# A change to a kernel

A Trainium2 kernel in Tile for eight cores. Each change is traced through the code before it is run; then its result is given, and at the end why.

## The inputs

From the reference program:

~~~python
kernel_name = 'mk_prb_d1_jaxref_r4_e2b38f'
~~~

The reference program's inputs, by name, type and shape, before any split over the cores:

~~~text
L0_attn_hidden_states: bfloat16 [2, 4096, 512]
L0_attn_Wq: bfloat16 [512, 512]
L0_attn_Wk: bfloat16 [512, 512]
L0_attn_Wv: bfloat16 [512, 512]
L0_attn_Wb: bfloat16 [512, 16]
L0_attn_o_norm_weight: bfloat16 [32]
L0_attn_Wo: bfloat16 [512, 512]
L0_ffn_gate_w: bfloat16 [512, 1536]
L0_ffn_up_w: bfloat16 [512, 1536]
L0_ffn_down_w: bfloat16 [1536, 512]
L0_ffn_gate_scale: bfloat16 [1536]
L0_ffn_up_scale: bfloat16 [1536]
L0_ffn_down_scale: bfloat16 [512]
~~~

## The kernel

This version passes the check below.

~~~python
from itertools import islice
from concourse import mybir
import concourse.bass as bass
from concourse.masks import make_identity
from concourse.kernels.custom_comms.mesh import tile_mesh_allgather_device
from concourse.kernels.custom_comms.operand import get_peer_info
from concourse.libnrt import PhysicalAddress, logical_to_physical_core_id
BF = mybir.dt.bfloat16
F32 = mybir.dt.float32
I32 = mybir.dt.int32
I16 = mybir.dt.int16
ALU = mybir.AluOpType
ACTF = mybir.ActivationFunctionType
AX = mybir.AxisListType
MESH = ("core_a", "core_b", "hbm")
GROUPS = [list(range(8))]
def input_shard_spec():
    return {
        "L0_attn_hidden_states": (None, MESH, None),
        "L0_ffn_gate_w": (MESH, None),
        "L0_ffn_up_w": (MESH, None),
        "L0_ffn_down_w": (None, MESH),
        "L0_ffn_down_scale": (MESH,),
    }
def bc(ap, axis, n):
    a = ap.unsqueeze(axis)
    shape = list(a.shape)
    shape[axis] = n
    return a.to_broadcast(shape)
class Meter:
    def __init__(self, engine, fixed, rate):
        self.engine, self.fixed, self.rate, self.busy = engine, fixed, rate, 0.0
    def cost(self, out):
        n = 1
        for d in out.shape[1:]:
            n *= d
        return self.fixed + n / self.rate
    def __getattr__(self, name):
        op = getattr(self.engine, name)
        def call(*args, **kw):
            out = kw["out"] if "out" in kw else args[0]
            self.busy += self.cost(out if kw.get("in_") is None else kw["in_"])
            return op(*args, **kw)
        return call
def rsqrt(vec, eng, pool, x, n, tag):
    kind = tag if tag == "ln" else ""
    y = pool.tile([128, n], F32, name=f"{tag}_y", tag=f"rs_y{kind}", bufs=1)
    t = pool.tile([128, n], F32, name=f"{tag}_t", tag=f"rs_t{kind}", bufs=1)
    h = pool.tile([128, n], F32, name=f"{tag}_h", tag=f"rs_h{kind}", bufs=1)
    vec.tensor_single_scalar(out=t[:].bitcast(I32), in_=x[:].bitcast(I32), scalar=1, op=ALU.logical_shift_right)
    vec.tensor_scalar(out=y[:].bitcast(I32), in0=t[:].bitcast(I32), scalar1=-1.0, scalar2=float(0x5F3759DF), op0=ALU.mult, op1=ALU.add)
    eng.tensor_scalar(out=h[:], in0=x[:], scalar1=-0.5, scalar2=None, op0=ALU.mult)
    for _ in range(2):
        eng.tensor_tensor(out=t[:], in0=y[:], in1=y[:], op=ALU.mult)
        eng.tensor_tensor(out=t[:], in0=t[:], in1=h[:], op=ALU.mult)
        eng.tensor_scalar(out=t[:], in0=t[:], scalar1=1.5, scalar2=None, op0=ALU.add)
        eng.tensor_tensor(out=y[:], in0=y[:], in1=t[:], op=ALU.mult)
    return y
def kernel(tc, ins, outs):
    nc = tc.nc
    out = outs[0]
    pid = nc.vector.partition_id()
    x_in = ins["L0_attn_hidden_states"]
    PE = nc.tensor
    E = mybir.EngineType
    Q = [slice(32 * q, 32 * q + 32) for q in range(4)]
    H = [slice(0, 64), slice(64, 128)]
    mine = [nc.dram_tensor(f"ffn_mine{i}", [98304], BF) for i in range(2)]
    wall = [nc.dram_tensor(f"ffn_all{i}", [8 * 98304], BF) for i in range(2)]
    land = [nc.dram_tensor(f"land{t}", [8, 128, 512], BF).rearrange("r p n -> p r n") for t in range(4)]
    const = tc.sbuf_pool(name="const", bufs=1)
    sm = tc.sbuf_pool(name="small", bufs=2)
    work = tc.sbuf_pool(name="work", bufs=3)
    big = tc.sbuf_pool(name="bigp", bufs=1)
    ppb = tc.psum_pool(name="ppb", bufs=2)
    pps = tc.psum_pool(name="pps", bufs=3)
    with const as const, sm as sm, work as work, big as big, ppb as ppb, pps as pps:
        def t4(name):
            return big.tile([128, 2048], BF, name=name, tag="t4", bufs=9)
        def nt(name):
            return big.tile([128, 4096], BF, name=name, tag="nt", bufs=4)
        def w1(name):
            return work.tile([128, 1024], BF, name=name, tag="w1", bufs=5)
        def psum2(name):
            return pps.tile([128, 2, 512], F32, name=name, tag="ps")
        vec, act = Meter(nc.vector, 0.06, 960), Meter(nc.scalar, 0.05, 1200)
        def evac(out, in_):
            top = max(vec.busy, act.busy)
            for m in (vec, act):
                m.busy = max(m.busy, top - 3.0)
            if vec.busy + vec.cost(out) < act.busy + act.cost(out):
                vec.tensor_copy(out, in_)
            else:
                act.copy(out, in_)
        xe = nt("xe")
        xs = [xe[:, t * 512:t * 512 + 512] for t in range(8)]
        Wkq = nt("wkq")
        Wv_ = t4("wv")
        W = {"k": Wkq[:, 0:2048], "q": Wkq[:, 2048:4096], "v": Wv_[:]}
        wb = const.tile([128, 4, 16], BF, name="wb")
        def load_w(nm):
            nc.sync.dma_start(out=W[nm].rearrange("p (k n) -> p k n", k=4),
                              in_=ins["L0_attn_W" + nm].rearrange("(k p) n -> p k n", p=128))
        for t in range(4):
            nc.sync.dma_start(out=xs[t], in_=x_in[0, t * 128:t * 128 + 128, :])
        load_w("k")
        nc.sync.dma_start(out=wb[:], in_=ins["L0_attn_Wb"].rearrange("(k p) n -> p k n", p=128))
        load_w("q")
        load_w("v")
        for t in range(4):
            nc.sync.dma_start(out=xs[4 + t], in_=x_in[1, t * 128:t * 128 + 128, :])
        fuse0 = const.tile([128, 12, 512], BF, name="fuse0")
        gsh, ush, dsh = (fuse0[:, 4 * i:4 * i + 4].rearrange("p a b -> p (a b)") for i in range(3))
        dsc = sm.tile([128, 64], BF, name="dsc", bufs=1)
        warm = const.tile([128, 512], BF, name="warm")
        vec.memset(warm[:], 0.0)
        act.activation(warm[:, 0:1], warm[:, 0:1], ACTF.Silu)
        wps = psum2("wps")[:, 0]
        for i in range(16):
            PE.matmul(wps, warm[:, 0:128], warm[:], start=True, stop=True)
        ident = const.tile([128, 128], BF, name="ident")
        make_identity(nc, ident[:])
        i32t = const.tile([128, 32], BF, name="i32t")
        i64t = const.tile([128, 64], BF, name="i64t")
        mlow = const.tile([128, 64], BF, name="mlow")
        mupp = const.tile([128, 64], BF, name="mupp")
        minc = const.tile([128, 64], BF, name="minc")
        for t, val, cmp, step, mult in ((mlow, -1.0, ALU.is_gt, -1, 1), (mupp, -1.0, ALU.is_gt, 1, -1), (minc, 1.0, ALU.is_ge, 1, -1)):
            nc.gpsimd.memset(t[:], val)
            for c in range(2):
                nc.gpsimd.affine_select(out=t[H[c], :], in_=t[H[c], :], compare_op=cmp, fill=0.0, base=0,
                                        pattern=[[step, 64]], channel_multiplier=mult)
        with nc.allow_non_contiguous_dma(reason="column shards"):
            nc.gpsimd.dma_start(out=gsh[:, 0:768], in_=ins["L0_ffn_gate_w"].rearrange("i (h n) -> (i h) n", h=2))
            nc.gpsimd.dma_start(out=ush[:, 0:768], in_=ins["L0_ffn_up_w"].rearrange("i (h n) -> (i h) n", h=2))
            nc.gpsimd.dma_start(out=dsh[:, 0:768].rearrange("p (k n) -> p k n", k=12),
                                in_=ins["L0_ffn_down_w"].rearrange("(k p) n -> p k n", p=128))
            nc.gpsimd.dma_start(out=dsc[:], in_=ins["L0_ffn_down_scale"][:].partition_broadcast(128))
        ind = const.tile([128, 4], BF, name="ind")
        ind32 = const.tile([128, 4], BF, name="ind32")
        vec.memset(ind[:], 0.0)
        vec.memset(ind32[:], 0.0)
        for q in range(4):
            vec.memset(ind[Q[q], q:q + 1], 1.0)
            vec.memset(ind32[Q[q], q:q + 1], 1.0 / 32)
        xnT = const.tile([128, 4, 8, 128], BF, name="xnT")
        def norm(b):
            mv = sm.tile([128, 4, 2], F32, name="mv")
            for t in range(4):
                st = sm.tile([128, 6], F32, name="st")
                vec.bn_stats(out=st[:], in_=xs[b * 4 + t])
                vec.bn_aggr(out=mv[:, t, :], in_=st[:])
            ve = sm.tile([128, 4], F32, name="ve")
            vec.tensor_scalar(out=ve[:], in0=mv[:, :, 1], scalar1=1e-5, scalar2=None, op0=ALU.add)
            rstd = rsqrt(vec, nc.gpsimd if b else vec, sm, ve, 4, "ln")
            for t in range(4):
                ps = ppb.tile([128, 4, 128], BF, name="pT", tag="pb")
                xn = w1("xn")
                vec.tensor_scalar(out=xn[:, 0:512], in0=xs[b * 4 + t], scalar1=mv[:, t, 0:1], scalar2=rstd[:, t:t + 1],
                                        op0=ALU.subtract, op1=ALU.mult)
                for k in range(4):
                    PE.transpose(ps[:, k], xn[:, k * 128:k * 128 + 128], ident[:])
                if b == 0:
                    for _ in range(3):
                        PE.matmul(wps, warm[:, 0:128], warm[:], start=True, stop=True)
                cp = act.copy if t % 2 else vec.tensor_copy
                cp(xnT[:, :, b * 4 + t, :], ps[:])
                yield
        wg = const.tile([128, 4, 1536], BF, name="wg")
        wu = const.tile([128, 4, 1536], BF, name="wu")
        wo = const.tile([128, 4, 512], BF, name="wo")
        onw = const.tile([128, 1], BF, name="onw")
        onwf = const.tile([128, 1], F32, name="onwf")
        wd = const.tile([128, 8, 12, 64], BF, name="wd")
        gsc = const.tile([128, 12], BF, name="gsc")
        usc = const.tile([128, 12], BF, name="usc")
        gscf = const.tile([128, 12], F32, name="gscf")
        uscf = const.tile([128, 12], F32, name="uscf")
        def weights():
            for sh in (gsh, ush, dsh):
                qm = t4("qm")
                src, e, m = sh[:, 0:768], sh[:, 1024:1792], qm[:].bitcast(F32)[:, 0:768]
                vec.tensor_single_scalar(out=e.bitcast(I16), in_=src.bitcast(I16), scalar=0x7F80, op=ALU.bitwise_and)
                vec.tensor_scalar(out=m, in0=e, scalar1=2.0 ** -6, scalar2=1.5 * 2.0 ** 20, op0=ALU.max, op1=ALU.mult)
                qs_ = t4("qsum")
                s = qs_[:].bitcast(F32)[:, 0:768]
                nc.gpsimd.tensor_tensor(out=s, in0=m, in1=src, op=ALU.add)
                nc.gpsimd.tensor_tensor(out=src, in0=s, in1=m, op=ALU.subtract)
            dv = dsh[:, 0:768].rearrange("p (k n) -> p k n", k=12)
            nc.gpsimd.tensor_tensor(out=dv, in0=dv, in1=bc(dsc[:], 1, 12), op=ALU.mult)
            for sh, d in ((gsh, mine[0]), (ush, mine[1])):
                nc.gpsimd.dma_start(out=d[:].rearrange("(p f) -> p f", p=128), in_=sh[:, 0:768])
            with tc.collective(replica_groups=GROUPS, shared_outs=[wall[0][:], wall[1][:], wd[:]], sems=3) as cc:
                for sem, full, dst, src, pat in ((cc.sems[0], wall[0][:], wall[0][:], mine[0][:], "R c -> S (R c)"),
                                                 (cc.sems[1], wall[1][:], wall[1][:], mine[1][:], "R c -> S (R c)"),
                                                 (cc.sems[2], wd[:], wd[:].rearrange("p r k n -> p r (k n)"), dsh[:, 0:768], "R p f -> S p R f")):
                    inc = cc.remote_dma_broadcast_einops(dst, src, remote_sem=sem, repeat=pat)
                    cc.wait_inc(sem, inc, acquire=[full])
            for w, d in ((wg, wall[0]), (wu, wall[1])):
                nc.sync.dma_start(out=w[:], in_=d[:].rearrange("(k p n) -> p k n", k=4, p=128))
        def scales():
            nc.sync.dma_start(out=wo[:], in_=ins["L0_attn_Wo"].rearrange("(k p) n -> p k n", p=128))
            for q in range(4):
                nc.sync.dma_start(out=onw[Q[q], :], in_=ins["L0_attn_o_norm_weight"][:].unsqueeze(1))
            with nc.allow_non_contiguous_dma(reason="per-channel scales"):
                nc.sync.dma_start(out=gsc[:], in_=ins["L0_ffn_gate_scale"].rearrange("(m p) -> p m", p=128))
                nc.sync.dma_start(out=usc[:], in_=ins["L0_ffn_up_scale"].rearrange("(m p) -> p m", p=128))
            vec.tensor_copy(gscf[:], gsc[:])
            vec.tensor_copy(uscf[:], usc[:])
            vec.tensor_copy(onwf[:], onw[:])
            vec.tensor_scalar(out=wo[:], in0=wo[:], scalar1=onwf[:], scalar2=None, op0=ALU.mult)
        FU = [[fuse0[:, m] for m in range(12)], []]
        def ffn_gate_up(m, b):
            pg = ppb.tile([128, 512], F32, name="pg", tag="pb")
            for k in range(4):
                PE.matmul(pg[:], wg[:, k, m * 128:m * 128 + 128], xnT[:, k, b * 4:b * 4 + 4, :], start=k == 0, stop=k == 3)
            sg = work.tile([128, 512], BF, name="sg", bufs=2)
            act.activation(sg[:], pg[:], ACTF.Silu, scale=gscf[:, m:m + 1])
            yield
            pu = ppb.tile([128, 512], F32, name="pu", tag="pb")
            for k in range(4):
                PE.matmul(pu[:], wu[:, k, m * 128:m * 128 + 128], xnT[:, k, b * 4:b * 4 + 4, :], start=k == 0, stop=k == 3)
            vec.scalar_tensor_tensor(out=FU[b][m], in0=pu[:], scalar=uscf[:, m:m + 1], in1=sg[:],
                                           op0=ALU.mult, op1=ALU.mult)
            yield
        send = const.tile([128, 2, 4, 64], BF, name="send")
        ST = [{}, {}]
        qe = const.tile([128, 128], F32, name="qeps")
        def proj(b):
            S = ST[b]
            KQ = big.tile([128, 4, 4, 2, 128], BF, name="KQ", tag="kq", bufs=2)
            K4 = big.tile([128, 4, 16, 32], BF, name="K4", tag="k4", bufs=2)
            X = [big.tile([128, 2, 16, 96], BF, name="X", tag="x6", bufs=4) for _ in range(2)]
            S.update(KQ=KQ, K4=K4, X=X)
            ZE = big.tile([128, 9, 4, 64], BF, name="ZE", tag="ZE", bufs=2)
            S["ZE"] = ZE
            nc.gpsimd.memset(ZE[:, 1:9, :, 0:32], 0.0)
            nc.gpsimd.memset(ZE[:, 0, :, 32:64], 0.0)
            nc.gpsimd.tensor_copy(ZE[:, 0, :, 0:32], bc(i32t[:], 1, 4))
            pz = ppb.tile([128, 4, 16], F32, name="pz", tag="pb")
            for t in range(4):
                for k in range(4):
                    PE.matmul(pz[:, t, :], xnT[:, k, b * 4 + t, :], wb[:, k, :], start=k == 0, stop=k == 3)
            th = sm.tile([128, 64], F32, name="th")
            act.activation(th[:], pz[:].rearrange("p t h -> p (t h)"), ACTF.Tanh, scale=0.5)
            sx = sm.tile([128, 128], F32, name="sx")
            vec.tensor_scalar(out=sx[:, 64:128], in0=th[:], scalar1=0.5, scalar2=0.5, op0=ALU.mult, op1=ALU.add)
            kraw = []
            for t in range(4):
                if b == 0:
                    if t % 2 == 0:
                        pk2 = psum2("pk")
                    pk = pk2[:, t % 2]
                else:
                    pk = ppb.tile([128, 512], F32, name="pk", tag="pb")[:]
                for k in range(4):
                    PE.matmul(pk, xnT[:, k, b * 4 + t, :], W["k"][:, k * 512:k * 512 + 512], start=k == 0, stop=k == 3)
                ks = w1("ks")
                act.activation(ks[:, 0:512], pk, ACTF.Square)
                if b:
                    if t % 2 == 0:
                        kr = w1("kr")
                    act.copy(kr[:, t % 2 * 512:t % 2 * 512 + 512], pk)
                    pk = kr[:, t % 2 * 512:t % 2 * 512 + 512]
                vec.tensor_reduce(out=sx[:, t * 16:t * 16 + 16], in_=ks[:, 0:512].rearrange("p (h d) -> p h d", d=32), axis=AX.X, op=ALU.add)
                kraw.append(pk)
                yield
            vec.tensor_scalar(out=sx[:, 0:64], in0=sx[:, 0:64], scalar1=1e-24, scalar2=None, op0=ALU.max)
            rs = rsqrt(vec, nc.gpsimd if b else vec, sm, sx, 128, "kb")
            sqb = sm.tile([128, 64], F32, name="sqb")
            ksc = sm.tile([128, 64], F32, name="ksc")
            vec.tensor_tensor(out=sqb[:], in0=sx[:, 64:128], in1=rs[:, 64:128], op=ALU.mult)
            vec.tensor_tensor(out=ksc[:], in0=sqb[:], in1=rs[:, 0:64], op=ALU.mult)
            def scale_k(t):
                vec.tensor_tensor(out=K4[:, t], in0=kraw[t].rearrange("p (h d) -> p h d", d=32),
                                  in1=bc(ksc[:, t * 16:t * 16 + 16], 2, 32), op=ALU.mult)
                if t % 2:
                    nc.gpsimd.tensor_copy(X[t // 2][:, :, :, 0:32], K4[:, t - 1:t + 1])
            if b == 0:
                for t in range(4):
                    scale_k(t)
            for g in range(4):
                pq = ppb.tile([128, 512], F32, name="pq", tag="pb")
                for k in range(4):
                    PE.matmul(pq[:], W["q"][:, k * 512 + g * 128:k * 512 + g * 128 + 128], xnT[:, k, b * 4:b * 4 + 4, :], start=k == 0, stop=k == 3)
                (evac if b else act.copy)(KQ[:, :, g, :, 64:128], pq[:].rearrange("p (t c i) -> p t c i", t=4, c=2))
                if b:
                    scale_k(g)
                yield
            V = t4("V")
            Vv = V[:].rearrange("p (t h i) -> p t h i", t=4, h=16)
            S["V"] = Vv
            for t in range(4):
                pv = ppb.tile([128, 512], F32, name="pv", tag="pb")
                for k in range(4):
                    PE.matmul(pv[:], xnT[:, k, b * 4 + t, :], W["v"][:, k * 512:k * 512 + 512], start=k == 0, stop=k == 3)
                vr = w1("vr")
                act.activation(vr[:, 0:512], pv[:], ACTF.Silu)
                vec.tensor_tensor(out=Vv[:, t], in0=vr[:, 0:512].rearrange("p (h d) -> p h d", d=32),
                                        in1=bc(sqb[:, t * 16:t * 16 + 16], 2, 32), op=ALU.mult)
                yield
            for t in range(4):
                ps = ppb.tile([128, 4, 128], BF, name="pT", tag="pb")
                for g in range(4):
                    PE.transpose(ps[:, g, :], K4[:, t, g * 4:g * 4 + 4].rearrange("p h d -> p (h d)"), ident[:])
                evac(KQ[:, t, :, :, 0:64], ps[:].rearrange("p g (c i) -> p g c i", c=2))
            yield
            qs = t4("qs")
            qsv = qs[:].rearrange("p (a c i) -> p a c i", a=16, c=2)
            KQa = KQ[:].rearrange("p t g c x -> p (t g) c x")
            nc.gpsimd.tensor_tensor(out=qsv, in0=KQa[:, :, :, 64:128], in1=KQa[:, :, :, 64:128], op=ALU.mult)
            yield
            pqs = ppb.tile([128, 16, 4], F32, name="pqs", tag="pb")
            for tg in range(16):
                PE.matmul(pqs[:, tg, :], qs[:, tg * 128:tg * 128 + 128], ind[:], start=True, stop=True)
            vec.tensor_scalar(out=qe[:, b * 64:b * 64 + 64], in0=pqs[:].rearrange("p a q -> p (a q)"), scalar1=1e-24, scalar2=32.0 * 1e-5, op0=ALU.max, op1=ALU.mult)
        def op64(lhsT, rhs, out, flip, acc=None):
            for sh in range(2):
                p = psum2("p64")
                if acc is not None:
                    for r in range(2):
                        for c in range(2):
                            PE.matmul(p[H[r], c].rearrange("p (s i) -> p s i", i=64), i64t[H[c], :], acc[H[c], r, sh * 8:sh * 8 + 8], start=True, stop=False)
                for s_ in range(8):
                    for r in range(2):
                        for c in range(2):
                            o = p[H[r], c] if flip else p[H[c], r]
                            PE.matmul(o[:, s_ * 64:s_ * 64 + 64], lhsT[H[c], r, sh * 8 + s_], rhs[H[c], r, sh * 8 + s_],
                                      start=acc is None, stop=acc is None or s_ == 7)
                evac(out[:, :, sh * 8:sh * 8 + 8], p[:].rearrange("p r (s i) -> p r s i", i=64))
                yield 0.65
        def op128(lhsT, rhs, out):
            for sq in range(4):
                p = psum2("p128")
                pv = p[:].rearrange("p c (s w i) -> p c s w i", s=4, w=2)
                for r in range(2):
                    for c in range(2):
                        PE.matmul(pv[H[r], c, :, 1], i64t[H[c], :], rhs[H[c], r, sq * 4:sq * 4 + 4, 1], start=True, stop=False, skip_group_check=True)
                for s_ in range(4):
                    for r in range(2):
                        for c in range(2):
                            PE.matmul(pv[H[r], c, s_], lhsT[H[c], r, sq * 4 + s_], rhs[H[c], r, sq * 4 + s_], start=False, stop=s_ == 3, skip_group_check=True)
                evac(out[:, :, sq * 4:sq * 4 + 4].rearrange("p r s w i -> p r (s w i)"), p[:])
                yield 0.15
        def stream(b, th):
            S = ST[b]
            KQ, K4, X, Vv, ZE = S["KQ"], S["K4"], S["X"][th], S["V"], S["ZE"]
            def m4(name):
                return t4(name)[:].rearrange("p (u s i) -> p u s i", u=2, s=16)
            def n8(name):
                return nt(name)[:].rearrange("p (u s w i) -> p u s w i", u=2, s=16, w=2)
            Ar, N0, M0 = m4("Ar"), m4("N0"), m4("M0")
            for u in range(2):
                for t in range(2):
                    p = psum2("pal")
                    pv = p[:].rearrange("p j (g w i) -> p j g w i", g=4, w=2)
                    for g in range(4):
                        for c in range(2):
                            for j in range(2):
                                q = Q[2 * u + j]
                                PE.matmul(pv[H[c], j, g], KQ[q, 2 * th + t, g, c, 0:64], KQ[q, 2 * th + t, g, c, :], start=True, stop=True)
                    av = Ar[:, u].rearrange("p (j t g) i -> p j t g i", j=2, t=2)
                    act.copy(av[:, :, t], pv[:, :, :, 0])
                    xv = X[:, t].rearrange("p (g u j) x -> p u j g x", u=2, j=2)
                    xl_ = xv[:, u, :, :, 32:96]
                    mi = minc[:].unsqueeze(1).unsqueeze(1).to_broadcast([128, 2, 4, 64])
                    if t:
                        vec.tensor_tensor(out=xl_, in0=pv[:, :, :, 1], in1=mi, op=ALU.mult)
                    else:
                        act.copy(xl_, pv[:, :, :, 1])
                        nc.gpsimd.tensor_tensor(out=xl_, in0=xl_, in1=mi, op=ALU.mult)
                    if t == 0:
                        yield 0.6
                vec.tensor_tensor(out=N0[:, u], in0=Ar[:, u], in1=bc(mlow[:], 1, 16), op=ALU.mult)
                vec.tensor_tensor(out=M0[:, u], in0=Ar[:, u], in1=bc(mupp[:], 1, 16), op=ALU.mult)
                yield 0.6
            NT1 = n8("NT1"); M2 = m4("M2")
            yield from op64(N0, M0, M2, True)
            for sq in range(4):
                p = psum2("p128")
                pv = p[:].rearrange("p c (s w i) -> p c s w i", s=4, w=2)
                for r in range(2):
                    for c in range(2):
                        PE.matmul(pv[H[r], c, :, 1], i64t[H[c], :], N0[H[c], r, sq * 4:sq * 4 + 4], start=True, stop=False, skip_group_check=True)
                        PE.matmul(pv[H[r], c, :, 1], i64t[H[c], :], bc(i64t[H[c], :], 1, 4), start=False, stop=False, skip_group_check=True)
                for s_ in range(4):
                    for r in range(2):
                        for c in range(2):
                            PE.matmul(pv[H[r], c, s_, 0], M0[H[c], r, sq * 4 + s_], N0[H[c], r, sq * 4 + s_], start=False, stop=s_ == 3, skip_group_check=True)
                evac(NT1[:, :, sq * 4:sq * 4 + 4].rearrange("p r s w i -> p r (s w i)"), p[:])
                yield 0.15
            NT2 = n8("NT2"); M4 = m4("M4")
            yield from op64(NT1[:, :, :, 0], M2, M4, True)
            yield from op128(M2, NT1, NT2)
            NT3 = n8("NT3"); M8 = m4("M8")
            yield from op64(NT2[:, :, :, 0], M4, M8, True)
            yield from op128(M4, NT2, NT3)
            M16 = m4("M16"); T = m4("T")
            yield from op64(NT3[:, :, :, 0], M8, M16, True)
            yield from op64(M8, NT3[:, :, :, 1], T, True, acc=NT3[:, :, :, 1])
            for sh in range(2):
                p = psum2("pt4")
                for s_ in range(8):
                    for r in range(2):
                        for c in range(2):
                            PE.matmul(p[H[c], r, s_ * 64:s_ * 64 + 64], M16[H[c], r, sh * 8 + s_], T[H[c], r, sh * 8 + s_], start=True, stop=True)
                tv = T[:, :, sh * 8:sh * 8 + 8]
                vec.tensor_tensor(out=tv, in0=p[:].rearrange("p r (s i) -> p r s i", i=64), in1=tv, op=ALU.add)
                yield 0.75
            W32 = t4("W32")[:, 0:1024].rearrange("p (u s i) -> p u s i", u=2, s=16)
            for src, last in ((T, False), (W32, True)):
                p = psum2("p32")
                for s_ in range(16):
                    for r in range(2):
                        for c in range(2):
                            PE.matmul(p[H[c], r, s_ * 32:s_ * 32 + 32], M16[H[c], r, s_], src[H[c], r, s_, 0:32], start=True, stop=True)
                pv = p[:].rearrange("p r (s i) -> p r s i", i=32)
                if last:
                    vec.tensor_tensor(out=T[:, :, :, 0:32], in0=pv, in1=T[:, :, :, 0:32], op=ALU.add)
                else:
                    evac(W32, pv)
                yield 1.4
            for t in range(2):
                for hh in range(2):
                    p = psum2("pzg")
                    for k in range(4):
                        for j in range(2):
                            h = hh * 8 + j * 4 + k
                            g, hq = h // 4, h % 4
                            for c in range(2):
                                PE.matmul(p[H[c], j, k * 96:k * 96 + 96], T[H[c], hq // 2, (hq % 2) * 8 + t * 4 + g], X[H[c], t, h], start=True, stop=True)
                    evac(X[:, t, hh * 8:hh * 8 + 8].rearrange("p (j k) x -> p j (k x)", j=2), p[:, :, 0:384])
                    yield 0.65
            p = psum2("pe")
            for t in range(2):
                for g in range(4):
                    for hq in range(4):
                        h = g * 4 + hq
                        for c in range(2):
                            PE.matmul(p[Q[hq], c, (t * 4 + g) * 32:(t * 4 + g) * 32 + 32], X[H[c], t, h, 0:32], Vv[H[c], 2 * th + t, h], start=True, stop=True)
            for c in range(2):
                n0 = 1 + 4 * th + c
                evac(ZE[:, n0:n0 + 3:2, :, 32:64], p[:, c, 0:256].rearrange("p (t g i) -> p t g i", t=2, g=4))
            yield 1.7
            for t in range(2):
                p = psum2("pf")
                pv = p[:, :, 0:384].rearrange("p c (g x) -> p c g x", g=4)
                for g in range(4):
                    for hq in range(4):
                        h = g * 4 + hq
                        for c in range(2):
                            PE.matmul(pv[Q[hq], c, g], K4[H[c], 2 * th + t, h], X[H[c], t, h], start=True, stop=True)
                kv = KQ[:, 2 * th + t].rearrange("p g c x -> p c g x")
                vec.tensor_tensor(out=kv[:, :, :, 0:32], in0=i32t[:].unsqueeze(1).unsqueeze(1).to_broadcast([128, 2, 4, 32]), in1=pv[:, :, :, 0:32], op=ALU.subtract)
                vec.tensor_tensor(out=kv[:, :, :, 64:128], in0=kv[:, :, :, 64:128], in1=pv[:, :, :, 32:96], op=ALU.subtract)
                yield 0.75
            if th == 0:
                S["HO"] = t4("HO")[:].rearrange("p (t g c i) -> p t g c i", t=4, g=4, c=2)
            HO = S["HO"]
            p = psum2("po2")
            for t in range(2):
                for g in range(4):
                    for hq in range(4):
                        h = g * 4 + hq
                        for c in range(2):
                            PE.matmul(p[Q[hq], c, (t * 4 + g) * 64:(t * 4 + g) * 64 + 64], Vv[H[c], 2 * th + t, h], X[H[c], t, h, 32:96], start=True, stop=True)
            evac(HO[:, 2 * th:2 * th + 2].rearrange("p t g c i -> p c (t g) i"), p[:].rearrange("p c (a i) -> p c a i", i=64))
            yield 1.7
        def late(b, th):
            S = ST[b]
            KQ, ZE, HO = S["KQ"], S["ZE"], S["HO"]
            for n in range(4 * th, 4 * th + 4):
                t, c = n // 2, n % 2
                p = psum2("psn")
                pv = p[:, 0, 0:256].rearrange("p (g x) -> p g x", g=4)
                for g in range(4):
                    for hq in range(4):
                        PE.matmul(pv[Q[hq], g], KQ[Q[hq], t, g, c, 0:32], ZE[Q[hq], n, g, :], start=True, stop=True)
                vec.tensor_tensor(out=ZE[:, n + 1], in0=pv, in1=ZE[:, n + 1], op=ALU.add)
                yield
            if th == 0:
                return
            pt = sm.tile([128, 128], BF, name="pt")
            ptt = sm.tile([128, 128], BF, name="ptt")
            vec.tensor_copy(pt[:].rearrange("p (g i) -> p g i", g=4), ZE[:, 8, :, 0:32])
            vec.transpose(out=ptt[:], in_=pt[:])
            vec.tensor_copy(send[:, b, :, 0:32], ptt[:].rearrange("p (g i) -> p g i", g=4))
            vec.tensor_copy(send[:, b, :, 32:64], ZE[:, 8, :, 32:64])
            yield
        def late2(b, t2):
            S = ST[b]
            KQ, ZE, HO = S["KQ"], S["ZE"], S["HO"]
            if t2 == 0:
                S["QE"] = t4("QE")[:].rearrange("p (t g c i) -> p t g c i", t=4, g=4, c=2)
            QE = S["QE"]
            for half in (0, 32):
                p = psum2("pqe")
                pv = p[:].rearrange("p t (c g i) -> p t c g i", c=2, g=4)
                for t in range(2):
                    for c in range(2):
                        for g in range(4):
                            for hq in range(4):
                                PE.matmul(pv[Q[hq], t, c, g], ZE[Q[hq], (2 * t2 + t) * 2 + c, g, half:half + 32], KQ[Q[hq], 2 * t2 + t, g, c, 64:128], start=True, stop=True)
                for t in range(2):
                    if half == 0:
                        evac(QE[:, 2 * t2 + t].rearrange("p g c i -> p c g i"), pv[:, t])
                    else:
                        ho = HO[:, 2 * t2 + t].rearrange("p g c i -> p c g i")
                        vec.tensor_tensor(out=ho, in0=pv[:, t], in1=ho, op=ALU.add)
                yield 1.2
        def seq(*gens):
            for g_ in gens:
                yield from g_
        def ffn(b, wait=0):
            for _ in range(wait):
                yield
            for m in range(12):
                if b and m % 6 == 0:
                    fz = big.tile([128, 6, 512], BF, name="fuse1", tag="x6", bufs=4)
                    FU[1] += [fz[:, i] for i in range(6)]
                yield from ffn_gate_up(m, b)
        XL, YX, SSEL = [], [], []
        def xload(b):
            xl = t4("xl")[:].rearrange("p (t n) -> p t n", t=4)
            nc.sync.dma_start(out=xl, in_=x_in[b].rearrange("(t p) n -> p t n", p=128))
            XL.append(xl)
        def exchange(b):
            allz = big.tile([128, 8, 4, 64], BF, name="allz", tag="k4", bufs=2)
            ST[b]["az"] = allz
            tile_mesh_allgather_device(tc, allz[:].rearrange("p r g s -> p r (g s)"), send[:, b].rearrange("p g s -> p (g s)"),
                                       "R p f -> S p R f", replica_groups=GROUPS)
            yield
        def prefix(b):
            az = ST[b]["az"]
            sall_ = w1("sall")
            sall = sall_[:].rearrange("p (r g i) -> p r g i", r=8, g=4)
            nc.gpsimd.memset(sall[:, 0], 0.0)
            vec.tensor_copy(sall[:, 1], az[:, 0, :, 32:64])
            for j in range(1, 7):
                p = psum2("pj")
                pj = p[:, 0, 0:128].rearrange("p (g i) -> p g i", g=4)
                for g in range(4):
                    for hq in range(4):
                        PE.matmul(pj[Q[hq], g, :], az[Q[hq], j, g, 0:32], sall[Q[hq], j, g, :], start=True, stop=True)
                vec.tensor_tensor(out=sall[:, j + 1], in0=pj, in1=az[:, j, :, 32:64], op=ALU.add)
                yield
            ssel = const.tile([128, 4, 32], BF, name=f"ssel{b}")
            vec.tensor_copy(ssel[:].rearrange("p g i -> p (g i)"), sall_[:][:, bass.ds(pid * 128, 128)])
            SSEL.append(ssel)
            yield
        def attn_out(b):
            S = ST[b]
            OTv = t4("OT")[:].rearrange("p (t g n) -> p t g n", t=4, g=4)
            S["OT"] = OTv
            QEv = S["QE"].rearrange("p t g c i -> p t g (c i)")
            HOv = S["HO"].rearrange("p t g c i -> p t g (c i)")
            osq = t4("osq")[:].rearrange("p (t g n) -> p t g n", t=4, g=4)
            pgs = []
            for g2 in range(2):
                p = psum2("pot")
                pv = p[:].rearrange("p j (t n) -> p j t n", t=4)
                for j in range(2):
                    g = 2 * g2 + j
                    PE.matmul(pv[:, j], ident[:], HOv[:, :, g], start=True, stop=False, skip_group_check=True)
                    for hq in range(4):
                        PE.matmul(pv[Q[hq], j], SSEL[b][Q[hq], g, :], QEv[Q[hq], :, g], start=False, stop=True, skip_group_check=True)
                pg = pv.rearrange("p j t n -> p t j n")
                act.activation(osq[:, :, 2 * g2:2 * g2 + 2], pg, ACTF.Square)
                if b == 0:
                    evac(OTv[:, :, 2 * g2:2 * g2 + 2], pg)
                pgs.append(pg)
                yield
            pos = psum2("pos")
            for t in range(4):
                for g in range(4):
                    PE.matmul(pos[:, 0, (t * 4 + g) * 4:(t * 4 + g) * 4 + 4], osq[:, t, g], ind32[:], start=True, stop=True)
            if b:
                for g2 in range(2):
                    act.copy(OTv[:, :, 2 * g2:2 * g2 + 2], pgs[g2])
            r2 = sm.tile([128, 64], F32, name="r2")
            vec.tensor_tensor(out=r2[:], in0=pos[:, 0, 0:64], in1=qe[:, b * 64:b * 64 + 64], op=ALU.add)
            rr = rsqrt(vec, vec if b else nc.gpsimd, sm, r2, 64, "ro")
            rb = t4("rb")[:].rearrange("p (a i) -> p a i", i=32)
            for t2 in range(2):
                vec.tensor_copy(rb[:, t2 * 32:t2 * 32 + 32], bc(rr[:, t2 * 32:t2 * 32 + 32], 2, 32))
            yield
            for t2 in range(2):
                p = psum2("pbr")
                for j in range(2):
                    for g in range(4):
                        a0 = ((2 * t2 + j) * 4 + g) * 4
                        PE.matmul(p[:, j, g * 128:g * 128 + 128], rb[:, a0:a0 + 4, :].rearrange("p a i -> p (a i)"), ident[:], start=True, stop=True)
                ov = OTv[:, 2 * t2:2 * t2 + 2].rearrange("p t g n -> p (t g n)")
                vec.tensor_tensor(out=ov, in0=p[:].rearrange("p j n -> p (j n)"), in1=ov, op=ALU.mult)
                yield
        def down(b, t, py, last):
            for m in range(12):
                PE.matmul(py[:].rearrange("p (r n) -> p r n", r=8), FU[b][m][:, t * 128:t * 128 + 128], wd[:, :, m], start=m == 0, stop=last and m == 11)
                if m % 4 == 3:
                    yield
        def mix(b, t, py, first):
            for g in range(4):
                PE.matmul(py[:], ST[b]["OT"][:, t, g], wo[:, g, :], start=first and g == 0, stop=g == 3)
        def tiles0():
            for t in range(4):
                py = ppb.tile([128, 512], F32, name="py", tag="pb")
                yield from down(0, t, py, False)
                mix(0, t, py, False)
                vec.tensor_tensor(out=XL[0][:, t], in0=py[:], in1=XL[0][:, t], op=ALU.add)
                yield
        def down1(n):
            xload(1)
            yx = t4("yx")[:].bitcast(F32).rearrange("p (t n) -> p t n", t=2)
            YX.append(yx)
            for t in range(n):
                py = ppb.tile([128, 512], F32, name="py", tag="pb")
                yield from down(1, t, py, True)
                vec.tensor_tensor(out=yx[:, t], in0=py[:], in1=XL[1][:, t], op=ALU.add)
        def tile1(t, n):
            py = ppb.tile([128, 512], F32, name="pw", tag="pb")
            if t >= n:
                for _ in down(1, t, py, False):
                    pass
            mix(1, t, py, t < n)
            vec.tensor_tensor(out=XL[1][:, t], in0=py[:], in1=YX[0][:, t] if t < n else XL[1][:, t], op=ALU.add)
        fill, owed = [], [0.0]
        def pump(k):
            owed[0] += k
            while owed[0] >= 1:
                owed[0] -= 1
                while fill and next(fill[0], "end") == "end":
                    fill.pop(0)
        def step(f):
            f()
            yield
        def turns(g_, f):
            for _ in g_:
                yield
                next(f)
                yield
        def rest(chain, per):
            for _ in chain:
                pump(per)
        p0, p1 = proj(0), proj(1)
        with tc.manual_schedule(engines={E.PE, E.DVE, E.Activation}):
            for _ in norm(0):
                pass
            for q in range(4):
                vec.tensor_copy(i32t[Q[q], :], ident[Q[q], Q[q]])
            for c in range(2):
                vec.tensor_copy(i64t[H[c], :], ident[H[c], H[c]])
            weights()
            for _ in range(14):
                next(p0)
        with tc.manual_schedule(engines={E.PE}):
            f0 = ffn(0)
            fill += [norm(1), islice(p1, 9), step(scales), turns(islice(p1, 4), f0), p0, islice(f0, 2), p1, f0, ffn(1)]
            lanes = [[stream(0, 0), stream(1, 0)], [stream(0, 1), stream(1, 1)]]
            chain, due, n = [], 0.0, 0
            def follow():
                while chain:
                    w = next(chain[0], "end")
                    if w != "end":
                        return w or 0.2
                    chain.pop(0)
                return 0
            while lanes[1]:
                for i, lane in enumerate(lanes):
                    if not lane or i and n < 19:
                        continue
                    w = next(lane[0], None)
                    if w is None:
                        lane.pop(0)
                        b = 1 - len(lane)
                        chain += [late(b, i), late2(b, 0)] if i == 0 else [late(b, 1)]
                        if i and b == 0:
                            chain += [exchange(0), late2(0, 1), prefix(0), attn_out(0)]
                        continue
                    pump(w * (2.2 if n < 19 else 0.58 if lanes[0] else 0.9))
                    due += 0.6
                    if due >= 1:
                        due -= 1
                        pump(0.4 * follow())
                n += 1
            xload(0)
            late_fill = [tiles0()]
            while chain:
                if len(chain) == 1:
                    fill += late_fill
                    late_fill = []
                follow()
                pump(1)
            for _ in exchange(1):
                pass
            fill.append(down1(2))
            rest(late2(1, 1), 0.5)
            rest(prefix(1), 1)
            last = attn_out(1)
            for _ in range(2):
                next(last)
                pump(1)
            next(last)
            while fill:
                pump(1)
            for _ in last:
                pass
            for t in range(4):
                tile1(t, 2)
        for t in range(4):
            land.append(nt("land")[:].rearrange("p (r n) -> p r n", r=8))
        with tc.collective(replica_groups=GROUPS, shared_outs=land, sems=8) as cc:
            for arm in tc.SwitchCoreId([E.Pool, E.SP], n=128):
                r = arm.logical % 8
                core = [PhysicalAddress.from_phys(logical_to_physical_core_id(arm.logical - r + k), node_id=arm.node_id_4) for k in range(8)]
                if r:
                    info = get_peer_info(arm.pa, core[0])
                    for t in range(8):
                        cc.remote_dma(land[t][:, r], XL[t // 4][:, t % 4], remote_sem=cc.sems[t], pid=info.peer_pid, routing_id=info.peer_routing_id,
                                      dma_engine_mask=info.peer_dma_mask)
                else:
                    total = sum(get_peer_info(core[k], core[0]).peer_dma_mask.bit_count() for k in range(1, 8))
                    cc.wait_entry_barrier(synchronizes=land)
                    for t in range(8):
                        cc.wait_inc(cc.sems[t], total, acquire=[land[t]])
                    for t in range(8):
                        b, n0 = t // 4, (t % 4) * 128
                        nc.sync.dma_start(out=out[b, n0:n0 + 128, :], in_=XL[t // 4][:, t % 4])
                        ov = out[b].rearrange("(r q p) d -> q p r d", r=8, q=4)
                        nc.sync.dma_start(out=ov[t % 4, :, 1:8], in_=land[t][:, 1:8])
~~~

## The check

Each version is built for the chip and then run in the instruction-level simulator with its race detector on. The run must end, and the outputs must be finite and agree with the reference within bounds. A version can fail by a data race, a semaphore race, a deadlock, NaN or inf, wrong values, a read of memory that it has not written, or a refusal by the build. The simulator fills memory that was never written with NaN and refuses most reads of bytes that still belong to an earlier tile. Tile gives a tile its slot at its first write; tiles of one tag take their slots in the order in which the code first writes them, while other ready work may be reordered; a deadlock over slots is found when the kernel is built.

## Change 1, to the kernel above

~~~diff
--- before.py
+++ after.py
@@ -364,16 +364,14 @@
                     xv = X[:, t].rearrange("p (g u j) x -> p u j g x", u=2, j=2)
                     xl_ = xv[:, u, :, :, 32:96]
                     mi = minc[:].unsqueeze(1).unsqueeze(1).to_broadcast([128, 2, 4, 64])
-                    if t:
-                        vec.tensor_tensor(out=xl_, in0=pv[:, :, :, 1], in1=mi, op=ALU.mult)
-                    else:
+                    if t == 0:
                         act.copy(xl_, pv[:, :, :, 1])
                         nc.gpsimd.tensor_tensor(out=xl_, in0=xl_, in1=mi, op=ALU.mult)
-                    if t == 0:
-                        yield 0.6
+                        yield 0.4
                 vec.tensor_tensor(out=N0[:, u], in0=Ar[:, u], in1=bc(mlow[:], 1, 16), op=ALU.mult)
                 vec.tensor_tensor(out=M0[:, u], in0=Ar[:, u], in1=bc(mupp[:], 1, 16), op=ALU.mult)
-                yield 0.6
+                vec.tensor_tensor(out=xl_, in0=pv[:, :, :, 1], in1=mi, op=ALU.mult)
+                yield 0.4 if u == 0 else 1.4
             NT1 = n8("NT1"); M2 = m4("M2")
             yield from op64(N0, M0, M2, True)
             for sq in range(4):
@@ -407,19 +405,21 @@
                 tv = T[:, :, sh * 8:sh * 8 + 8]
                 vec.tensor_tensor(out=tv, in0=p[:].rearrange("p r (s i) -> p r s i", i=64), in1=tv, op=ALU.add)
                 yield 0.75
-            W32 = t4("W32")[:, 0:1024].rearrange("p (u s i) -> p u s i", u=2, s=16)
+            W32 = w1("W32")[:].rearrange("p (u s i) -> p u s i", u=2, s=16)
             for src, last in ((T, False), (W32, True)):
-                p = psum2("p32")
-                for s_ in range(16):
-                    for r in range(2):
-                        for c in range(2):
-                            PE.matmul(p[H[c], r, s_ * 32:s_ * 32 + 32], M16[H[c], r, s_], src[H[c], r, s_, 0:32], start=True, stop=True)
-                pv = p[:].rearrange("p r (s i) -> p r s i", i=32)
-                if last:
-                    vec.tensor_tensor(out=T[:, :, :, 0:32], in0=pv, in1=T[:, :, :, 0:32], op=ALU.add)
-                else:
-                    evac(W32, pv)
-                yield 1.4
+                for sh in range(2):
+                    p = psum2("p32")
+                    ss = slice(sh * 8, sh * 8 + 8)
+                    for s_ in range(8):
+                        for r in range(2):
+                            for c in range(2):
+                                PE.matmul(p[H[c], r, s_ * 32:s_ * 32 + 32], M16[H[c], r, sh * 8 + s_], src[H[c], r, sh * 8 + s_, 0:32], start=True, stop=True)
+                    pv = p[:, :, 0:256].rearrange("p r (s i) -> p r s i", i=32)
+                    if last:
+                        vec.tensor_tensor(out=T[:, :, ss, 0:32], in0=pv, in1=T[:, :, ss, 0:32], op=ALU.add)
+                    else:
+                        evac(W32[:, :, ss], pv)
+                    yield 0.7
             for t in range(2):
                 for hh in range(2):
                     p = psum2("pzg")
~~~

### Trace

1. The diff in order.
 (a) `stream`, u/t loop: the masked write of `xl_` for t=1 moves from before `N0`/`M0` to after them. It touches `p` (tag "ps", 2 banks), `X[:, t]` and `minc`.
 (b) Yield weights in that loop go from 0.6 four times to 0.4, 0.4, 0.4, 1.4. These feed `pump`.
 (c) `W32` moves from tag "t4" (9 slots) to tag "w1" (5 slots, 1024 bf16).
 (d) Each `p32` pass splits into two halves of 8 `s_`, each with its own `psum2` and a yield of 0.7. A stream's yields go from 38 to 40.

2. Hunk (a): which `pv` and `xl_` does the moved line see? After the inner loop, Python keeps the names from t=1, so `pv` is the second `pal` tile and `xl_` is `X[:, 1]` viewed at the current u. The t=0 half is still copied by `act.copy` and masked on GpSimd from SBUF, so GpSimd touches no PSUM. Shapes agree: `pv[:, :, :, 1]` is [128,2,4,64], as are `mi` and `xl_`. The VectorE op has one PSUM input and one SBUF input, which the Trainium skill allows, since it bars only a second PSUM tensor. Every `xl_` block is written once for each (u,t), before `pzg` reads it.

3. Does the longer hold on `p` stall the 3 "ps" slots? No yield lies between the t=1 matmuls and the moved op, so no other `psum2` is created in between. `N0` and `M0` read `Ar[:, u]`, whose t=1 part `act.copy` fills from the same `p`. ScalarE and VectorE both read these banks; the tile tracker orders same-bank pairs from different engines. This closes.

4. Hunk (d), indices. sh=0, s_=0 reads `M16[...,0]` and `src[...,0,0:32]` and writes columns 0:32. s_=7 writes 224:256. sh=1, s_=7 reads index 15. The evacuated slice `p[:, :, 0:256]` is [128,2,8,32], exactly the written columns, and `H[c]` over both c covers all 128 partitions. `W32[:, :, ss]` and `T[:, :, ss, 0:32]` have the same shape. The view of 1024 as u=2, s=16 gives i=32.

5. Does pass 2 change `T` before something needs the old value? Pass 1 reads all of `T[...,0:32]` in both halves first. Pass 2 multiplies `W32`, not `T`, and each half adds only to its own `ss`. Half 1 therefore reads old `T[8:16]`. The sum is the same as before. Each of the matmuls carries `start=True` with nothing accumulated over it, so cleared bits in the bank cost nothing.

6. "w1" slots: can `W32` starve? Other users are `xn`, `ks`, `kr`, `vr` and `sall`. Pump total after n=18: weights 2.6+1.3+0.6+1.3+0.6+1.3+0.15 = 7.85, times 2.2 = 17.27. W32 of stream(0,0) comes at n=28. Lane 0 steps 19–27 add 4.55 and lane 1 steps 0–8 add 4.35; times 0.58 that is 5.16, giving 22.4 units. Fill order is norm(1) 4, p1 9, scales 1, turns 8. V's last `vr` is unit 19, so every `kr`, `ks` and `vr` is already in program order before it. Later, `sall` overlaps at most the W32 tiles of two lanes: 3 of 5. This closes.

7. Does stream(1,0) start before p1 fills `ST[1]`? It now starts at n=41 (40 yields, pop at n=40). By n=39 the pump is 17.27+0.58·(14.85+8.15) = 30.6. p1's last pieces are units 25 and 26. This closes with margin.

8. "t4" with the shifted lanes. Live per stream: steps 1–3 Ar,N0,M0; 4–9 N0,M0,M2; 10–23 two; 24–25 M8,M16,T; 26–31 M16,T (formerly with W32); 32–35 T. At n=20–22: Wv,V0,qs0,V1 (4) + lane 0 two + lane 1 three = 9. Wv's last read is unit 19; the pump passes it at n=22 (17.27+0.58·3.7 = 19.4). At n=24: V0,qs0,V1 + 3 + 3 = 9. This fits exactly.

9. Second squeeze: at n=43, V0,V1,HO0 + Ar,N0,M0 + M8,M16,T = 9. Would `QE` make ten? `due` counts 0.6 per step. The fifth `follow` from n=40 falls at n=44, behind lane 0 step 3. `Ar` is last read by that step's N0/M0, none of which waits for QE, so its slot frees. `M8` is last read at lane 1 step 25 by matmuls into PSUM; M2 comes at n=45. The count stays at 9, and during n=47–50 it is one lower than with W32 in t4.

10. Third squeeze: attn_out(0) follows 5+1+2+7 = 15 turns from n=60, so at n=73. Lane 0 has then finished step 31, so M16 is dead. V1,HO0,QE0,T,M2,M4 plus osq,OT make 8. After lane 0 empties at n=81, QE1 arrives near n=89 beside V1,HO1,OT0,M16,T: 6.

11. Tag "x6": `fuse1` needs X slots of batch 0. The pump at n=58 is about 44.8. The first `fuse1` write is unit 45 (X(0,0) ended at n=39) and the second is unit 57, past n=58 when X(0,1) ended. The NT1–NT3 overlaps in "nt" are spaced by 19 or 22 steps. Tag "k4": `allz` follows the last K4 read in `pf` of stream(0,1). These close.

12. PSUM: the two extra `p32` tiles per stream are each evacuated before the next yield. attn_out(0) evacuates at once. attn_out(1), which holds three, runs after all streams. No semaphore, collective or DMA line moves.

13. Weighing: no certain fault was found. The riskiest new access is the late `xl_` read of `pv`, closed by the absence of any `psum2` between the matmuls and that line. The remaining doubt is the "t4" packing at exactly 9 near n=20–24 and n=43–45, where each needed release precedes its demand. The forecast is a pass.

Verdict before the run: it passes the check (chance of passing: 88 in 100).

### Result

The version passed the check.

## Why change 1 passed

A near version deadlocked:

~~~text
concourse.bass_interp.DeadlockException: Deadlock detected!
Tile allz_4410 (needed by I-4412, InstRemoteDMABroadcastHostgenTriggerAnt from custom_comms/mesh.py::135) is waiting for a slot of tag 'k4' of pool 'bigp' (bufs=2); all of that tag's slots are held by K4_314, K4_630.
Tile W32_3256 (needed by I-3290, InstTensorCopy from kernel.py::43) is waiting for a slot of tag 't4' of pool 'bigp' (bufs=9); all of that tag's slots are held by HO_2497, M0_2635, M16_2662, M2_3013, N0_2634, QE_2899, T_2663, V_1011, V_421.
If the tiles on a line above must be live at the same time, raise bufs= for their tag or give some of them another tag.
[cut]
~~~

From that version to this one:

~~~diff
--- before.py
+++ after.py
@@ -406,5 +406,5 @@
                 vec.tensor_tensor(out=tv, in0=p[:].rearrange("p r (s i) -> p r s i", i=64), in1=tv, op=ALU.add)
                 yield 0.75
-            W32 = t4("W32")[:, 0:1024].rearrange("p (u s i) -> p u s i", u=2, s=16)
+            W32 = w1("W32")[:].rearrange("p (u s i) -> p u s i", u=2, s=16)
             for src, last in ((T, False), (W32, True)):
                 for sh in range(2):
~~~

The result turns on slots of tag "t4" (`bufs=9`). Counted from the code, not run: lane 1's stream(0,1) starts at n=19 and reaches `p32` at its step 28, n=47. Lane 0's stream(1,0), started at n=41, is then at step 6. Live in t4 are V of both batches, HO, QE, lane 0's N0, M0, M2 and lane 1's M16, T: nine.

The near version takes `W32` from `t4("W32")`, a tenth. Its message lists exactly those nine holders and W32_3256 waiting.

None can free. PE is under `manual_schedule`, so its matmuls keep program order. The second `p32` pass, which reads W32, comes at n=49. The last reads of M0 and N0 come at lane 0's step 9, n=50, and V of batch 0 is read later still by `po2`. The allz line is likely a consequence: its K4 slot needs `pf`, behind the same block.

`W32 = w1("W32")[:]` takes the tile out of t4. By n=28 every `xn`, `ks`, `kr` and `vr` has been issued, and the four W32 lives do not overlap, so w1's five slots suffice. The rule is in the code and the message.

On a chip. No chip run of this version is shown, and a pass in the simulator leaves that open.

The trace in hindsight. Step 9 decided it: t4 stays at nine, "one lower than with W32 in t4" for n=47–50, so the old tag gives ten, as the message shows.

Step 2 is false in "written once for each (u,t)": the t=0 block is written twice, by `act.copy` and then in place by GpSimd. Both writes come before `pzg`, so nothing turns on it.

Step 11's pump of about 44.8 at n=58 holds. The weights for n=19–58 sum to 14.85+7.7+22.7 = 45.25, and 17.27+0.58·45.25 = 43.5. The line `pump(0.4 * follow())` adds four times 0.08 for `late(0, 0)` and twice 0.48 for `late2(0, 0)`, 1.28 in all. The `fuse1` write at unit 45 follows X(0,0)'s end.

Step 13 is true but names too narrow a window, "exactly 9 near n=20–24 and n=43–45": the nine holders also stand at n=47–50, where the near version stopped.

The result settles the doubts on t4, w1 and the late `xl_` read for the checker.

To carry over. When interleaved streams share a pool tag and a change lengthens them or retags a tile, count the live tiles of each tag at the steps where the lanes overlap, and check that each needed release stands earlier in the fixed engine order than the demand.
